# A change to a kernel

A Trainium2 kernel in Tile. Each change is traced through the code before it is run; then its result is given, and at the end why.

## The kernel

This version passes the check below. Parts that the changes do not touch are left out, as marked.

~~~python
from contextlib import ExitStack
import concourse.bass as bass
import concourse.tile as tile
from concourse import mybir
from concourse.bass import ds
from concourse.masks import make_identity
from concourse._compat import with_exitstack
F32 = mybir.dt.float32
I32 = mybir.dt.int32
AF = mybir.ActivationFunctionType
ALU = mybir.AluOpType
AX = mybir.AxisListType
PSUM = bass.MemoryType.PSUM
DRAM = bass.MemoryType.DRAM
P = 128
H, D, R, T = 8, 16, 6, 4
SC = 15
SE = SC * P
HALO = 48
FRONT = 64
BIG = 1e30
# ... lines 22 to 31 stand in the diff
    def __init__(self, ctx, tc, a):
        self.ctx, self.tc, self.nc, self.a = ctx, tc, tc.nc, a
        self.N, self.E = a["x"].shape[0], a["src"].shape[0]
        assert a["x"].shape[1] == P
        self.NT = cdiv(self.N, P)
        self.NB = cdiv(self.N, 4 * P)
        self.NC = cdiv(self.E, P)
# ... lines 39 to 44 stand in the diff
        return min(P, self.N - t * P)
    def load_rows(self, eng, t, src, shift):
        n = self.E - shift
        full = n // P
        nb, r, rem = full // P, full % P, n % P
        if nb:
            eng.dma_start(t[:, 0:nb, :], self.dview(src, shift, [[P, P], [P * P, nb], [1, P]]))
        if r:
            eng.dma_start(t[0:r, nb, :], self.dview(src, shift + nb * P * P, [[P, r], [1, P]]))
        if rem:
            eng.dma_start(t[r:r + 1, nb, 0:rem], self.dview(src, shift + full * P, [[P, 1], [1, rem]]))
    def edges(self):
        nc, tc, a = self.nc, self.tc, self.a
        E, G, CB, NC = self.E, self.G, self.CB, self.NC
        W = CB * P
        keep = self.keep
        self.idxT = keep.tile([P, W], I32, name="idxT")
        self.srcT = keep.tile([P, W], I32, name="srcT")
        self.relT = keep.tile([P, W], F32, name="relT")
        self.ewT = keep.tile([P, W], F32, name="ewT")
# ... lines 65 to 70 stand in the diff
                ti = sb.tile([P, CB, P], I32, name=nm + "i", tag="ti", bufs=2)
                nc.vector.memset(ti, int(pad))
                self.load_rows(eng, ti, src, shift)
                tf = sb.tile([P, CB, P], F32, name=nm + "f")
                nc.vector.tensor_copy(tf, ti)
                return tf
            d0 = ints(a["dst"], 0, PADV, "d0", nc.sync)
            sf = ints(a["src"], 0, 0, "sf", nc.scalar)
# ... lines 79 to 84 left out
            nc.sync.dma_start(self.dview(self.dstp, FRONT, [[P, P], [P * P, CB], [1, P]]), dS)
            fr = sb.tile([2, FRONT], F32, name="fr")
            nc.vector.memset(fr, -1e36)
            nc.sync.dma_start(self.dview(self.dstp, 0, [[FRONT + W * P, 2], [1, FRONT]]), fr)
            bl = sb.tile([1, 2, G], I32, name="bl")
            nc.scalar.dma_start(bl[:, 0, :], self.dview(a["dst"], 0, [[SE, 1], [SE, G]]))
            if G > 1:
                nc.scalar.dma_start(bl[:, 1, 0:G - 1], self.dview(a["dst"], SE - 1, [[SE, 1], [SE, G - 1]]))
            nc.scalar.dma_start(bl[:, 1, G - 1:G], self.dview(a["dst"], E - 1, [[SE, 1], [1, 1]]))
            nc.vector.tensor_copy(self.basei, bl[:, 0, :])
            bf = sb.tile([1, 2, G], F32, name="bf")
            nc.vector.tensor_copy(bf, bl)
            pb = ps.tile([P, G], F32, name="pb", tag="pb")
# ... lines 98 to 103 stand in the diff
            dT = sb.tile([P, W], F32, name="dT")
            for b in range(CB):
                pt = ps.tile([P, 4, P], F32, name="pt", tag="pt")
                for i, s in enumerate((fi, sf, d0, wf)):
                    nc.tensor.transpose(pt[:, i, :], s[:, b, :], self.ident)
                cs = slice(b * P, b * P + P)
                nc.vector.tensor_copy(self.idxT[:, cs], pt[:, 0, :])
                nc.vector.tensor_copy(self.srcT[:, cs], pt[:, 1, :])
                nc.scalar.copy(dT[:, cs], pt[:, 2, :])
                nc.scalar.copy(self.ewT[:, cs], pt[:, 3, :])
            gf = min(G, W // SC)
            nc.vector.tensor_tensor(
                self.relT[:, 0:gf * SC].rearrange("p (g c) -> p g c", c=SC),
                dT[:, 0:gf * SC].rearrange("p (g c) -> p g c", c=SC),
                base[:, 0:gf].unsqueeze(2).to_broadcast([P, gf, SC]), op=ALU.subtract)
# ... lines 119 to 124 stand in the diff
            nc.vector.tensor_sub(d1, d1, d0)
            nc.vector.tensor_reduce(sl[:, 0:1], d1, axis=AX.XY, op=ALU.min)
            nc.vector.tensor_sub(dh, dh, d0)
            nc.vector.tensor_reduce(sl[:, 1:2], dh, axis=AX.XY, op=ALU.min)
            nc.vector.tensor_scalar(sl[:, 1:2], sl[:, 1:2], -1.0, None, op0=ALU.add)
            nc.vector.tensor_tensor(sl[:, 2:3], sl[:, 0:1], sl[:, 1:2], op=ALU.min)
            pf = ps.tile([1, P], F32, name="pf", tag="pb")
            nc.tensor.transpose(pf, sl[:, 2:3], self.ident)
            lo = sb.tile([1, 3 * G + P], F32, name="lo")
            nc.vector.tensor_copy(lo[:, 3 * G:], pf)
            nc.vector.tensor_sub(lo[:, 0:G], bf[:, 0, :], bf[:, 1, :])
            nc.vector.tensor_scalar(lo[:, 0:G], lo[:, 0:G], float(P - 1), None, op0=ALU.add)
            lim = sb.tile([1, G], F32, name="lim")
# ... lines 138 to 145 left out
    def low(self, g):
        return max(0, (SE * g * self.N) // self.E - 96)
    def consts(self):
        nc, tc, a = self.nc, self.tc, self.a
        N, NT = self.N, self.NT
        keep = self.keep
        self.ident = keep.tile([P, P], F32, name="ident")
        make_identity(nc, self.ident)
        self.ones = keep.tile([P, P], F32, name="ones")
        nc.vector.memset(self.ones, 1.0)
        ii = keep.tile([P, P], I32, name="ii")
        nc.gpsimd.iota(ii, pattern=[[1, P]], base=0, channel_multiplier=0)
        self.iota = keep.tile([P, P], F32, name="iota")
        nc.vector.tensor_copy(self.iota, ii)
        ip = keep.tile([P, 1], I32, name="ip")
# ... lines 161 to 170 stand in the diff
        nc.scalar.dma_start(self.gb[:, 0, :], a["L0_gnn_ln_gamma"].partition_broadcast(P))
        nc.scalar.dma_start(self.gb[:, 1, :], a["L0_gnn_ln_beta"].partition_broadcast(P))
        self.Wl = keep.tile([P, 3, P], F32, name="Wl")
        self.bn = keep.tile([P, 3, 3], F32, name="bn")
        for l in range(3):
            nc.scalar.dma_start(self.Wl[:, l, :], a[f"L1_gnn_W{l + 1}"])
            for i, nm in enumerate(("b", "g", "be")):
                nc.scalar.dma_start(self.bn[:, l, i:i + 1], a[f"L1_gnn_{nm}{l + 1}"].unsqueeze(1))
        self.mg = keep.tile([P, NT, T], F32, name="mg")
        self.cx = keep.tile([P, NT], F32, name="cx")
        with tc.tile_pool(name="ct", bufs=1) as sb, tc.tile_pool(name="ctp", bufs=1, space=PSUM) as ps:
            ti = sb.tile([NT, P], I32, name="ti")
# ... lines 183 to 190 left out
            pt = ps.tile([P, NT], F32, name="pt")
# ... lines 192 to 203 left out
    def sort_nodes(self, sb, ps):
        nc = self.nc
        N, NT, NS = self.N, self.NT, self.NS
# ... lines 207 to 210 left out
        nc.gpsimd.affine_select(Ls, self.ones, pattern=[[1, P]], compare_op=ALU.is_ge, fill=0.0, base=-1, channel_multiplier=-1)
        Mf = M.rearrange("p k t -> p (k t)")
        cnt = ps.tile([P, T * NT], F32, name="cnt", tag="s0")
        nc.tensor.matmul(cnt, self.ones, Mf, start=True, stop=True)
# ... lines 215 to 250 left out
        nc.gpsimd.iota(ni, pattern=[[P, NT]], base=0, channel_multiplier=1)
        nf = sb.tile([P, NT], F32, name="nf")
# ... lines 253 to 270 left out
        nc.gpsimd.iota(fi, pattern=[[P, NS]], base=self.NA, channel_multiplier=1)
# ... lines 272 to 282 left out
        nc.vector.tensor_scalar(ty, ty, float(NODE), None, op0=ALU.mult)
        nc.vector.tensor_copy(self.wofs, ty)
    def weights(self, sb, ps):
# ... lines 286 to 294 left out
        for i, nm in enumerate(("rel_att", "rel_msg")):
            bd = sb.tile([P, R, P], F32, name="bd" + nm)
# ... lines 297 to 301 left out
        pr = sb.tile([P, R], F32, name="pr")
# ... lines 303 to 320 left out
    def nodes(self):
        nc, tc, a = self.nc, self.tc, self.a
        N, NT, NB = self.N, self.NT, self.NB
        self.NS = NS = (N + T * (P - 1)) // P
        rows = self.NA
        self.node = self.dram.tile([(rows + NS * P) * STRIDE], F32, name="node")
        self.node_rows = self.dview(self.node, 0, [[STRIDE, rows + NS * P], [1, STRIDE]])
        self.kv = self.dview(self.node, 0, [[2 * P, rows * (R + 1)], [1, 2 * P]])
        self.qt = self.dview(self.node, R * 2 * P, [[STRIDE, rows], [1, P]])
        with tc.tile_pool(name="nw", bufs=1) as wb:
# ... lines 331 to 334 left out
            with tc.tile_pool(name="ns", bufs=1) as sb, tc.tile_pool(name="nsp", bufs=1, space=PSUM) as ps:
# ... lines 336 to 339 left out
                n0 = N
# ... lines 341 to 345 left out
            with tc.tile_pool(name="nd", bufs=3) as sb, tc.tile_pool(name="ndp", bufs=2, space=PSUM) as ps:
                last = None
# ... lines 348 to 367 left out
                for s in range(NS):
# ... lines 369 to 376 left out
                    for i in range(4):
                        w = 4 * P if i < 3 else P
                        pr = ps.tile([P, 4 * P], F32, name="prow", tag="prow", bufs=4)
                        last = nc.tensor.matmul(pr[:, 0:w], xT, self.wc[:, ds(wo + i * 4 * P, w)], start=True, stop=True)
# ... lines 381 to 387 left out
                    for o in scs:
                        tc.declare_no_dep(sc.ins, o.ins, reason="each node's row is written once")
                    scs.append(sc)
    def rsqrt(self, pool, out, v, shape, tag):
        nc = self.nc
        pr = shape[0]
        ti = pool.tile([P] + shape[1:], I32, name=tag + "i", tag=tag + "i")[0:pr]
        t = pool.tile([P] + shape[1:], F32, name=tag + "t", tag=tag + "t")[0:pr]
        nc.vector.tensor_scalar(ti, v.bitcast(I32), 1, None, op0=ALU.logical_shift_right)
        nc.vector.tensor_scalar(out.bitcast(I32), ti, -1.0, float(0x5F3759DF), op0=ALU.mult, op1=ALU.add)
        for c in (3.0, 12.0, 768.0):
            nc.vector.tensor_mul(t, out, out)
            nc.vector.tensor_mul(t, t, v)
            nc.vector.scalar_tensor_tensor(out, t, -c, out, op0=ALU.add, op1=ALU.mult)
# ... lines 402 to 423 stand in the diff
        n0 = b * 4 * P
        nn = min(4 * P, N - n0)
        tl = list(range(4 * b, min(4 * b + 4, self.NT)))
        k = len(tl)
        cols = k * P
        cs = slice(n0, n0 + cols)
        nf = nn // P
        xr = sb.tile([P, 4, P], F32, name="exr", tag="exr")
# ... lines 432 to 491 stand in the diff
            eng.dma_start(dram[n0:n0 + nf * P, :].rearrange("(t p) f -> p t f", p=P), t[:, 0:nf, :])
        if nn % P:
            eng.dma_start(dram[n0 + nf * P:n0 + nn, :], t[0:nn % P, nf, :])
    def base_at(self, eng, g, after):
        with ExitStack() as s:
            if after is not None:
                s.enter_context(self.tc.issue_after(after.ins))
            return eng.value_load(self.basei[0:1, g:g + 1], min_val=0, max_val=self.N - 1)
# ... lines 500 to 546 stand in the diff
                    pa = st[g - 1]["ax"]
                    nc.scalar.copy(ax[:, 0, :], pa[:, SC, :])
                    nc.scalar.copy(pa[:, SC + 1, :], ax[:, 1, :])
# ... lines 550 to 561 stand in the diff
                nc.tensor.matmul(pa[0:rows, HALO + P:L], ax[:, 2:nch + 2, :].rearrange("p c h -> p (c h)"), self.ident[:, 0:HALO], start=True, stop=True)
                dd = sb.tile([SC * H, L + 1], F32, name="dd", tag="dd")
                nc.vector.tensor_sub(dd[0:rows, :], dh[0:rows, 0:L + 1], dh[0:rows, 1:L + 2])
                fw = sb.tile([SC * H, L], F32, name="fw", tag="fw")
                nc.vector.tensor_tensor_scan(fw[0:rows, :], dd[0:rows, 0:L], pa[0:rows, :], NEG, op0=ALU.add, op1=ALU.max)
                bw = sb.tile([SC * H, P + HALO], F32, name="bw", tag="bw")
                nc.vector.tensor_tensor_scan(bw[0:rows, ::-1], dd[0:rows, HALO + 1:L + 1][:, ::-1], fw[0:rows, HALO:L][:, ::-1], NEG, op0=ALU.add, op1=ALU.max)
                pT = sb.tile([SC * H, P], F32, name="pT", tag="pT")
                nc.vector.tensor_sub(pT[0:rows, :], pa[0:rows, HALO:HALO + P], bw[0:rows, 0:P])
# ... lines 571 to 612 stand in the diff
            nch = min(SC, self.NC - g * SC)
            hg = sb.tile([P, SC, P], F32, name="hg", tag="hg", bufs=4)
            for c in range(nch):
                col = g * SC + c
                nc.gpsimd.indirect_dma_start(
                    out=hg[:, c, :], out_offset=None, in_=tab,
                    in_offset=bass.IndirectOffsetOnAxis(ap=self.srcT[:, col:col + 1], axis=0))
            S = sb.tile([P, SC, P], F32, name="Sw", tag="Sw")
            for c in range(nch):
                col = g * SC + c
                last = nc.vector.tensor_scalar(S[:, c, :], self.iota, self.relT[:, col:col + 1], self.ewT[:, col:col + 1], op0=ALU.is_equal, op1=ALU.mult)
            pu = ps.tile([P, P], F32, name="pcu", tag="pcu", bufs=2)
            for c in range(nch):
                nc.tensor.matmul(pu, hg[:, c, :], S[:, c, :], start=(c == 0), stop=(c == nch - 1))
            bd = self.base_at(nc.vector, g, last)
            nc.vector.tensor_add(self.agg[:, ds(bd, P)], self.agg[:, ds(bd, P)], pu)
    def conv_layers(self, conv):
        nc, tc, a = self.nc, self.tc, self.a
# ... lines 631 to 643 stand in the diff
                for b in range(NB):
# ... lines 645 to 651 stand in the diff
                    nc.vector.bn_stats(st[:, b, :], yT[:, n0:n1])
                mv = sb.tile([P, 2], F32, name="bmv", tag="bmv")
                nc.vector.bn_aggr(mv, st)
                v = sb.tile([P, 1], F32, name="bv", tag="bv")
                r = sb.tile([P, 1], F32, name="br", tag="br")
                nc.vector.tensor_scalar(v, mv[:, 1:2], EPS, None, op0=ALU.add)
                self.rsqrt(sb, r, v, [P, 1], "b")
                nc.vector.tensor_mul(r, r, self.bn[:, l, 1:2])
                sh = sb.tile([P, 1], F32, name="bsh", tag="bsh")
                nc.vector.tensor_mul(sh, mv[:, 0:1], r)
                nc.vector.tensor_sub(sh, self.bn[:, l, 2:3], sh)
                for b in range(NB):
                    n0 = b * 4 * P
                    tl = list(range(4 * b, min(4 * b + 4, NT)))
                    k = len(tl)
                    nn = min(4 * P, N - n0)
                    n1 = n0 + nn
                    ht = sb.tile([P, 4 * P], F32, name="ht", tag="ht", bufs=3)
# ... lines 670 to 690 stand in the diff
                            nc.vector.tensor_add(rows[:, 0:nf, :], x1[:, 0:nf, :], pt[:, 0:nf, :])
                        if rem:
                            nc.vector.memset(rows[:, nf, :], 0.0)
# ... lines 694 to 700 stand in the diff
        pe = ps.tile([P, P], F32, name="peq", tag="peq")
        nc.tensor.transpose(pe, dcol.to_broadcast([P, P]), self.ident)
        eq = sb.tile([P, P], F32, name="eq", tag="eq")
        nc.vector.tensor_scalar(eq, pe, dcol, None, op0=ALU.is_equal)
        return eq
    def column(self, sb, src, i, dt, nm):
        t = sb.tile([P, 1], dt, name=nm, tag=nm)
        self.nc.vector.tensor_copy(t, src[:, ds(i, 1)])
        return t
    def rows_at(self, sb, tab, idx, w, nm):
        t = sb.tile([P, w], F32, name=nm, tag=nm)
        self.nc.gpsimd.indirect_dma_start(out=t, out_offset=None, in_=tab,
                                          in_offset=bass.IndirectOffsetOnAxis(ap=idx, axis=0))
# ... lines 714 to 716 left out
    def dst_any(self, sb):
        nc, tc = self.nc, self.tc
        W = self.CB * P
        df = sb.tile([P, W], F32, name="dfT")
        with tc.tile_pool(name="da", bufs=1) as tb, tc.tile_pool(name="dap", bufs=2, space=PSUM) as ps:
            ti = tb.tile([P, self.CB, P], I32, name="dai")
            nc.vector.memset(ti, self.N)
# ... lines 724 to 726 left out
            for b in range(self.CB):
                pt = ps.tile([P, P], F32, name="dpt", tag="dpt")
                nc.tensor.transpose(pt, tf[:, b, :], self.ident)
                nc.vector.tensor_copy(df[:, b * P:b * P + P], pt)
        return df
    def attention_any(self):
        nc, tc = self.nc, self.tc
        NC, NT = self.NC, self.NT
# ... lines 735 to 743 stand in the diff
            nc.vector.memset(ini, NEG)
            z = sb.tile([P, AW], F32, name="zac")
            nc.vector.memset(z, 0.0)
            for t in range(NT + 1):
                nc.sync.dma_start(mx[t * P:t * P + P, :], ini)
                nc.sync.dma_start(acc[t * P:t * P + P, :], z)
            with tc.For_i(0, NC, 1) as i:
                ic = self.column(sb, self.idxT, i, I32, "ic")
                dc = self.column(sb, df, i, F32, "dcf")
                di = sb.tile([P, 1], I32, name="dci")
                nc.vector.tensor_copy(di, dc)
                kv = self.rows_at(sb, self.kv, ic, 2 * P, "akv")
# ... lines 756 to 758 left out
                pr = sb.tile([P, P], F32, name="apr")
# ... lines 760 to 766 left out
                m = sb.tile([P, H], F32, name="am")
                for h in range(H):
# ... lines 769 to 773 left out
                    nc.vector.tensor_reduce(m[:, h:h + 1], sel, axis=AX.X, op=ALU.max)
                old = self.rows_at(sb, mx, di, H, "amo")
                nc.vector.tensor_tensor(m, m, old, op=ALU.max)
                self.rows_to(mx, di, m)
            with tc.For_i(0, NC, 1) as i:
                ic = self.column(sb, self.idxT, i, I32, "ic")
                dc = self.column(sb, df, i, F32, "dcf")
                ew = self.column(sb, self.ewT, i, F32, "ewc")
                di = sb.tile([P, 1], I32, name="dci")
                nc.vector.tensor_copy(di, dc)
                kv = self.rows_at(sb, self.kv, ic, 2 * P, "akv")
                av_t = sb.tile([P, H], F32, name="avt")
# ... lines 786 to 815 stand in the diff
        acc = self.dram.tile([NT * P + P, P], F32, name="cacc", tag="cacc", bufs=1)
        with tc.tile_pool(name="ca", bufs=1) as tb, tc.tile_pool(name="cap", bufs=1, space=PSUM) as tp:
            df = self.df
            for t in range(NT + 1):
                r = tb.tile([P, P], F32, name="crow", tag="crow", bufs=2)
                w = min(P, max(0, self.N - t * P))
                if w < P:
# ... lines 823 to 825 left out
                nc.sync.dma_start(acc[t * P:t * P + P, :], r)
            with tc.For_i(0, self.NC, 1) as i:
                sc = self.column(tb, self.srcT, i, I32, "csc")
                dc = self.column(tb, df, i, F32, "cdc")
                ew = self.column(tb, self.ewT, i, F32, "cew")
                di = tb.tile([P, 1], I32, name="cdi")
# ... lines 832 to 835 left out
                pu = tp.tile([P, P], F32, name="ccu")
                nc.tensor.matmul(pu, eq, hg, start=True, stop=True)
                old = self.rows_at(tb, acc, di, P, "cco")
                nc.vector.tensor_add(old, old, pu)
                self.rows_to(acc, di, old)
            for t in range(NT):
                r = tb.tile([P, P], F32, name="crow", tag="crow", bufs=2)
                nc.sync.dma_start(r, acc[t * P:t * P + P, :])
                pt = tp.tile([P, P], F32, name="cpt", tag="cpt", bufs=2)
                nc.tensor.transpose(pt, r, self.ident)
                nc.vector.tensor_copy(self.agg[:, t * P:t * P + P], pt)
    def build(self):
# ... lines 848 to 855 stand in the diff
            self.tabs.append(self.dram.tile([self.N, P], F32, name=f"tab{l}"))
        self.consts()
        self.nodes()
        ok = nc.values_load(self.flag[0:1, 0:1], min_val=0, max_val=1)
        with tc.If(ok > 0) as cmp:
            self.attention_fast()
            self.conv_layers(self.conv_fast)
# ... lines 863 to 891 left out
~~~

## The check

Each version is built for the chip and then run in the instruction-level simulator with its race detector on. The run must end, and the outputs must be finite and agree with the reference within bounds. A version can fail by a data race, a semaphore race, a deadlock, NaN or inf, wrong values, a read of memory that it has not written, or a refusal by the build. The simulator fills memory that was never written with NaN and refuses most reads of bytes that still belong to an earlier tile. Tile gives a tile its slot at its first write; tiles of one tag take their slots in the order in which the code first writes them, while other ready work may be reordered; a deadlock over slots is found when the kernel is built. The race detector takes semaphore waits and drains, with what follows from them, as order. Queue order serves between TensorE's matmuls and transposes, except in the row-tile case below; on another engine it does not order a compute instruction's write after an earlier compute instruction's read, whatever the distance. It also counts as data races, when nothing orders them, two engines on one PSUM bank and 32-partition quadrant, reads included; two matmuls from different row tiles of one tiling mode into one bank and quadrant; and two Pool instructions in which different Q7 cores both read or both write the same 16 partitions, the cores being counted from each operand's start partition. A wait on an engine's compute instruction covers its earlier compute instructions. Most reads of SBUF or PSUM bytes last written under another tensor's name are refused, padding included.

## Change 1, to the kernel above

~~~diff
--- before.py
+++ after.py
@@ -22,10 +22,9 @@
 NEG = -3.0e38
 PADV = 16384.0
 EPS = 1e-5
-DC = 32
 NODE = R * 2 * P + P
 STRIDE = (R + 1) * 2 * P
-AW = P + DC + 1
+AW = P + H + 1
 def cdiv(a, b):
     return -(-a // b)
 class Gnn:
@@ -39,6 +38,7 @@
         self.CB = cdiv(self.NC, P)
         self.G = cdiv(self.NC, SC)
         self.NA = self.NT * P + P
+        assert self.NC - (self.G - 1) * SC > 1
     def dview(self, ap, off, dims):
         return bass.AP(tensor=ap.tensor, offset=ap.offset + off, ap=dims)
     def tile_rows(self, t):
@@ -65,6 +65,8 @@
         self.dstp = self.dram.tile([FRONT + W * P + FRONT], F32, name="dstp")
         self.basei = keep.tile([1, G], I32, name="basei")
         self.basepS = keep.tile([P, G], F32, name="basepS")
+        self.carry = keep.tile([P, G], F32, name="carry")
+        self.nrelT = keep.tile([P, W], F32, name="nrelT")
         self.flag = keep.tile([1, 1], I32, name="flag")
         with tc.tile_pool(name="eg", bufs=1) as sb, tc.tile_pool(name="egp", bufs=2, space=PSUM) as ps:
             def ints(src, shift, pad, nm, eng):
@@ -98,6 +100,8 @@
             nc.tensor.matmul(pb, self.ones[0:1, :], bf[:, 0, :], start=True, stop=True)
             base = sb.tile([P, G], F32, name="base")
             nc.vector.tensor_copy(base, pb)
+            nc.vector.tensor_sub(self.carry[:, 1:G], base[:, 1:G], base[:, 0:G - 1])
+            nc.vector.tensor_scalar(self.carry[:, 1:G], self.carry[:, 1:G], self.iotap, None, op0=ALU.is_equal)
             nc.vector.tensor_scalar(self.basepS, base, self.iotap, BIG, op0=ALU.add, op1=ALU.mult)
             fi = sb.tile([P, CB, P], F32, name="fi")
             nc.vector.scalar_tensor_tensor(fi, sf, float(R + 1), ef, op0=ALU.mult, op1=ALU.add)
@@ -119,6 +123,7 @@
             if gf * SC < W:
                 rest = slice(gf * SC, W)
                 nc.vector.tensor_scalar(self.relT[:, rest], dT[:, rest], base[:, G - 1:G], None, op0=ALU.subtract)
+            nc.vector.tensor_scalar(self.nrelT, self.relT, -1.0, None, op0=ALU.mult)
             d1 = ints(a["dst"], 1, PADV, "d1", nc.sync)
             dh = ints(a["dst"], HALO, 2 * PADV, "dh", nc.scalar)
             sl = sb.tile([P, 3], F32, name="sl")
@@ -161,10 +166,6 @@
         nc.gpsimd.iota(ip, pattern=[[0, 1]], base=0, channel_multiplier=1)
         self.iotap = keep.tile([P, 1], F32, name="iotap")
         nc.vector.tensor_copy(self.iotap, ip)
-        self.Ex = keep.tile([H, P], F32, name="Ex")
-        nc.vector.memset(self.Ex, 1.0)
-        nc.gpsimd.affine_select(self.Ex, self.Ex, pattern=[[1, P]], compare_op=ALU.is_ge, fill=0.0, base=0, channel_multiplier=-D)
-        nc.gpsimd.affine_select(self.Ex, self.Ex, pattern=[[-1, P]], compare_op=ALU.is_ge, fill=0.0, base=D - 1, channel_multiplier=D)
         self.Wa = keep.tile([P, T, P], F32, name="Wa")
         nc.scalar.dma_start(self.Wa, a["L0_gnn_Wa"].rearrange("t i o -> i t o"))
         self.gb = keep.tile([P, 2, P], F32, name="gb")
@@ -402,22 +403,25 @@
         nc.vector.tensor_scalar(out, out, -1.0 / 8192, None, op0=ALU.mult)
     def aggr(self, pool, mv, src, n, tag):
         nc = self.nc
+        st = pool.tile([P, 4, 6], F32, name=tag + "st", tag=tag + "st")
         for i in range(n):
-            st = pool.tile([P, 6], F32, name=tag + "st", tag=tag + "st")
-            nc.vector.bn_stats(st, src[:, i, :])
-            nc.vector.bn_aggr(mv[:, i, :], st)
-    def norm(self, pool, out, src, n, tag):
+            nc.vector.bn_stats(st[:, i, :], src[:, i, :])
+        for i in range(n):
+            nc.vector.bn_aggr(mv[:, i, :], st[:, i, :])
+    def stats(self, pool, src, n, tag):
         nc = self.nc
         mv = pool.tile([P, 4, 2], F32, name=tag + "mv", tag=tag + "mv")
         self.aggr(pool, mv, src, n, tag)
         v = pool.tile([P, 4], F32, name=tag + "v", tag=tag + "v")
         r = pool.tile([P, 4], F32, name=tag + "r", tag=tag + "r")
         nc.vector.tensor_scalar(v[:, 0:n], mv[:, 0:n, 1], EPS, None, op0=ALU.add)
-        self.rsqrt(pool, r[:, 0:n], v[:, 0:n], [P, 4][0:1] + [n], tag)
+        self.rsqrt(pool, r[:, 0:n], v[:, 0:n], [P, n], tag)
         b = pool.tile([P, 4], F32, name=tag + "b", tag=tag + "b")
         nc.vector.scalar_tensor_tensor(b[:, 0:n], mv[:, 0:n, 0], -1.0, r[:, 0:n], op0=ALU.mult, op1=ALU.mult)
+        return r, b
+    def scaled(self, out, src, r, b, n):
         for i in range(n):
-            nc.scalar.activation(out[:, i, :], src[:, i, :], AF.Identity, bias=b[:, i:i + 1], scale=r[:, i:i + 1])
+            self.nc.scalar.activation(out[:, i, :], src[:, i, :], AF.Identity, bias=b[:, i:i + 1], scale=r[:, i:i + 1])
     def epilogue(self, b, sb, ps):
         nc, a = self.nc, self.a
         N = self.N
@@ -432,60 +436,65 @@
         if nf:
             nc.sync.dma_start(xr[:, 0:nf, :], a["x"][n0:n0 + nf * P, :].rearrange("(t p) f -> p t f", p=P))
         if nn % P:
-            nc.vector.memset(xr[:, nf, :], 0.0)
+            nc.gpsimd.memset(xr[:, nf, :], 0.0)
             nc.sync.dma_start(xr[0:nn % P, nf, :], a["x"][n0 + nf * P:n0 + nn, :])
-        rd = sb.tile([H, 4 * P], F32, name="rd", tag="rd")
-        nc.vector.tensor_scalar(rd[:, 0:cols], self.den[0:H, cs], 1e-9, None, op0=ALU.max)
-        nc.vector.reciprocal(rd[:, 0:cols], rd[:, 0:cols])
+        ar = sb.tile([P, 4, AW], F32, name="ar", tag="ar")
+        nc.sync.dma_start(ar[:, 0:k, :], self.acc[n0:n0 + cols, :].rearrange("(t p) f -> p t f", p=P))
+        yield
+        rd = sb.tile([P, 4, H], F32, name="rd", tag="rd")
+        nc.vector.tensor_scalar(rd[:, 0:k, :], ar[:, 0:k, P:P + H], 1e-9, None, op0=ALU.max)
+        nc.vector.reciprocal(rd[:, 0:k, :], rd[:, 0:k, :])
+        am = ar[:, 0:k, 0:P].rearrange("p t (h d) -> p t h d", d=D)
+        nc.vector.tensor_tensor(am, am, rd[:, 0:k, :].unsqueeze(3).to_broadcast([P, k, H, D]), op=ALU.mult)
+        dg = sb.tile([P, 4], F32, name="dg", tag="dg")
+        dq = sb.tile([P, 4], F32, name="dq", tag="dq")
+        dr = sb.tile([P, 4], F32, name="dr", tag="dr")
+        dc = sb.tile([P, 4], F32, name="dc", tag="dc", bufs=2)
+        nc.vector.tensor_scalar(dg[:, 0:k], ar[:, 0:k, P + H], 1.0, None, op0=ALU.add)
+        nc.vector.tensor_scalar(dq[:, 0:k], dg[:, 0:k], 1e-30, None, op0=ALU.max)
+        self.rsqrt(sb, dr[:, 0:k], dq[:, 0:k], [P, k], "dq")
+        nc.vector.scalar_tensor_tensor(dc[:, 0:k], dg[:, 0:k], 0.0, dr[:, 0:k], op0=ALU.is_gt, op1=ALU.mult)
+        yield
         pe = ps.tile([P, 4 * P], F32, name="pe", tag="ep")
-        nc.tensor.matmul(pe[:, 0:cols], self.Ex, rd[:, 0:cols], start=True, stop=True)
+        for i in range(k):
+            nc.tensor.transpose(pe[:, i * P:i * P + P], ar[:, i, 0:P], self.ident)
         hT = sb.tile([P, 4 * P], F32, name="hT", tag="hT")
-        nc.vector.tensor_mul(hT[:, 0:cols], self.agg[:, cs], pe[:, 0:cols])
-        dg = self.den[DC:DC + 1, cs]
-        dq = sb.tile([P, 4 * P], F32, name="dq", tag="dq")[DC:DC + 1, 0:cols]
-        dr = sb.tile([P, 4 * P], F32, name="dr", tag="dr")[DC:DC + 1, 0:cols]
-        dp = sb.tile([P, 4 * P], F32, name="dp", tag="dp")[DC:DC + 1, 0:cols]
-        di = sb.tile([P, 4 * P], I32, name="di", tag="di")[DC:DC + 1, 0:cols]
-        nc.vector.tensor_scalar(dg, dg, 1.0, None, op0=ALU.add)
-        nc.vector.tensor_scalar(dq, dg, 1e-30, None, op0=ALU.max)
-        nc.vector.tensor_scalar(di, dq.bitcast(I32), 1, None, op0=ALU.logical_shift_right)
-        nc.vector.tensor_scalar(dr.bitcast(I32), di, -1.0, float(0x5F3759DF), op0=ALU.mult, op1=ALU.add)
-        for _ in range(3):
-            nc.vector.tensor_mul(dp, dr, dr)
-            nc.vector.tensor_mul(dp, dp, dq)
-            nc.vector.tensor_scalar(dp, dp, -0.5, 1.5, op0=ALU.mult, op1=ALU.add)
-            nc.vector.tensor_mul(dr, dr, dp)
-        nc.vector.scalar_tensor_tensor(dg, dg, 0.0, dr, op0=ALU.is_gt, op1=ALU.mult)
-        pd = ps.tile([P, 4], F32, name="pd", tag="ep")
-        for i in range(k):
-            nc.tensor.matmul(pd[:, i:i + 1], self.den[DC:DC + 1, n0 + i * P:n0 + i * P + P], self.ones[DC:DC + 1, 0:1], start=True, stop=True)
-        dc = sb.tile([P, 4], F32, name="dc", tag="dc")
-        nc.vector.tensor_copy(dc[:, 0:k], pd[:, 0:k])
+        nc.scalar.copy(hT[:, 0:cols], pe[:, 0:cols])
+        pd = ps.tile([4, P], F32, name="pd", tag="ep")
+        nc.tensor.transpose(pd[0:k, :], dc[:, 0:k], self.ident)
+        dw = sb.tile([4, P], F32, name="dw", tag="dw")
+        nc.scalar.copy(dw[0:k, :], pd[0:k, :])
+        nc.sync.dma_start(self.dinvd[n0:n0 + cols].rearrange("(t p) -> t p", p=P), dw[0:k, :])
         y = sb.tile([P, 4, P], F32, name="y", tag="y")
+        for i, t in enumerate(tl):
+            nc.scalar.activation(y[:, i, :], xr[:, i, :], AF.Copy, scale=self.cx[:, t:t + 1])
+        yield
         for i, t in enumerate(tl):
             po = ps.tile([P, T, P], F32, name="po", tag="ep")
             nc.tensor.matmul(po.rearrange("p t f -> p (t f)"), hT[:, i * P:i * P + P], self.Wa.rearrange("p t f -> p (t f)"), start=True, stop=True)
-            nc.scalar.activation(y[:, i, :], xr[:, i, :], AF.Copy, scale=self.cx[:, t:t + 1])
             for j in range(T):
                 nc.vector.scalar_tensor_tensor(y[:, i, :], po[:, j, :], self.mg[:, t, j:j + 1], y[:, i, :], op0=ALU.mult, op1=ALU.add)
-        z = sb.tile([P, 4, P], F32, name="z", tag="z")
-        self.norm(sb, z, y, k, "n1")
+            if i == 1:
+                yield
+        yield
+        z = y
+        r, bb = self.stats(sb, y, k, "n1")
+        yield
+        self.scaled(z, y, r, bb, k)
+        yield
         g = self.gb[:, 0, :].unsqueeze(1).to_broadcast([P, k, P])
         bt = self.gb[:, 1, :].unsqueeze(1).to_broadcast([P, k, P])
         nc.vector.tensor_tensor(z[:, 0:k, :], z[:, 0:k, :], g, op=ALU.mult)
         nc.vector.tensor_tensor(z[:, 0:k, :], z[:, 0:k, :], bt, op=ALU.add)
         nc.vector.tensor_tensor(z[:, 0:k, :], z[:, 0:k, :], xr[:, 0:k, :], op=ALU.add)
-        x1 = sb.tile([P, 4, P], F32, name="x1", tag="x1")
-        self.norm(sb, x1, z, k, "n2")
-        hs = sb.tile([P, 4, P], F32, name="hs", tag="hs")
-        for i in range(k):
-            nc.scalar.activation(hs[:, i, :], x1[:, i, :], AF.Copy, scale=dc[:, i:i + 1])
+        r, bb = self.stats(sb, z, k, "n2")
+        yield
+        x1 = ar[:, :, 0:P]
+        self.scaled(x1, z, r, bb, k)
+        for i, t in enumerate(tl):
+            nc.scalar.activation(self.hsr[:, t, :], x1[:, i, :], AF.Copy, scale=dc[:, i:i + 1])
         self.store_rows(nc.sync, self.x1d, n0, x1, nn)
-        self.store_rows(nc.sync, self.tabs[0], n0, hs, nn)
-        ph = ps.tile([P, 4 * P], F32, name="ph", tag="ep")
-        for i in range(k):
-            nc.tensor.transpose(ph[:, i * P:i * P + P], hs[:, i, :], self.ident)
-        nc.scalar.copy(self.agg[:, cs], ph[:, 0:cols])
+        self.store_rows(nc.sync, self.tabs[0], n0, self.hsr[:, tl[0]:tl[0] + k, :], nn)
     def store_rows(self, eng, dram, n0, t, nn):
         nf = nn // P
         if nf:
@@ -500,47 +509,49 @@
     def attention_fast(self):
         nc, tc = self.nc, self.tc
         G = self.G
-        nc.vector.memset(self.agg, 0.0)
-        nc.gpsimd.memset(self.den, 0.0)
         with tc.tile_pool(name="at", bufs=2) as sb, tc.tile_pool(name="ep", bufs=1) as eb, \
                 tc.tile_pool(name="atp", bufs=1, space=PSUM) as ps, tc.tile_pool(name="epp", bufs=2, space=PSUM) as eps:
-            ub = []
-            for i in range(2):
-                u = eb.tile([P, AW], F32, name=f"u{i}", tag=f"u{i}")
-                nc.vector.memset(u[:, P + H:P + DC], 0.0)
-                ub.append(u)
+            z0 = eb.tile([P, AW], F32, name="z0", tag="z0")
+            nc.gpsimd.memset(z0, 0.0)
+            n0 = self.low(G - 1)
+            while n0 < self.NA:
+                n = min(P, self.NA - n0)
+                nc.sync.dma_start(self.acc[n0:n0 + n, :], z0[0:n, :])
+                n0 += n
             st = {}
+            KW = 2 * P + H + 1
             def load(g):
                 nch = min(SC, self.NC - g * SC)
-                kv = sb.tile([P, SC, 2 * P], F32, name="kvt", tag="kvt", bufs=3)
+                kv = sb.tile([P, SC, KW], F32, name="kvt", tag="kvt", bufs=4)
                 for c in range(nch):
                     col = g * SC + c
                     nc.gpsimd.indirect_dma_start(
-                        out=kv[:, c, :], out_offset=None, in_=self.kv,
+                        out=kv[:, c, 0:2 * P], out_offset=None, in_=self.kv,
                         in_offset=bass.IndirectOffsetOnAxis(ap=self.idxT[:, col:col + 1], axis=0))
                 bq = self.base_at(nc.sync, g, st.get("dma"))
                 qw = sb.tile([P, P], F32, name="qw", tag="qw", bufs=3)
                 nc.sync.dma_start(qw, self.qt[ds(bq, P), :])
                 dbc = sb.tile([P, SE], F32, name="dbc", tag="dbc")
                 ne = nch * P
-                nc.scalar.dma_start(dbc[:, 0:ne], self.dstp[FRONT + g * SE:FRONT + g * SE + ne].partition_broadcast(P))
+                nc.sync.dma_start(dbc[:, 0:ne], self.dstp[FRONT + g * SE:FRONT + g * SE + ne].partition_broadcast(P))
                 dh = sb.tile([SC * H, P + 2 * HALO + 2], F32, name="dh", tag="dh", bufs=3)
                 st["dma"] = nc.sync.dma_start(dh[0:nch * H, :], self.dview(self.dstp, FRONT + g * SE - HALO - 1, [[P, nch], [0, H], [1, P + 2 * HALO + 2]]))
+                nc.scalar.copy(kv[:, 0:nch, 2 * P + H], self.ewT[:, g * SC:g * SC + nch])
                 st[g] = dict(nch=nch, kv=kv, qw=qw, dbc=dbc, dh=dh)
             def scores(g):
                 s = st[g]
-                nch, ne = s["nch"], s["nch"] * P
-                ST = s["dbc"]
-                nc.vector.tensor_scalar(ST[:, 0:ne], s["dbc"][:, 0:ne], self.basepS[:, g:g + 1], None, op0=ALU.is_equal)
-                pr = sb.tile([P, SC, P], F32, name="prod", tag="prod", bufs=1)
+                nch, ne, kv, ST = s["nch"], s["nch"] * P, s["kv"], s["dbc"]
+                nc.vector.tensor_scalar(ST[:, 0:ne], ST[:, 0:ne], self.basepS[:, g:g + 1], None, op0=ALU.is_equal)
+                ax = sb.tile([P, SC + 2, H], F32, name="ax", tag="ax", bufs=3)
                 for c0 in range(0, nch, 4):
                     k = min(4, nch - c0)
                     pq = ps.tile([P, 4, P], F32, name="pqe", tag="pqe", bufs=2)
                     for i in range(k):
                         nc.tensor.matmul(pq[:, i, :], ST[:, (c0 + i) * P:(c0 + i + 1) * P], s["qw"], start=True, stop=True)
-                    nc.vector.tensor_tensor(pr[:, c0:c0 + k, :], s["kv"][:, c0:c0 + k, 0:P], pq[:, 0:k, :], op=ALU.mult)
-                ax = sb.tile([P, SC + 2, H], F32, name="ax", tag="ax", bufs=3)
-                nc.vector.tensor_reduce(ax[:, 1:1 + nch, :], pr[:, 0:nch, :].rearrange("p c (h d) -> p c h d", d=D), axis=AX.X, op=ALU.add)
+                    nc.vector.tensor_tensor(kv[:, c0:c0 + k, 0:P], kv[:, c0:c0 + k, 0:P], pq[:, 0:k, :], op=ALU.mult)
+                for c0, c1 in ((0, min(8, nch)), (8, nch)):
+                    if c1 > c0:
+                        nc.vector.tensor_reduce(ax[:, 1 + c0:1 + c1, :], kv[:, c0:c1, 0:P].rearrange("p c (h d) -> p c h d", d=D), axis=AX.X, op=ALU.add)
                 if g == 0:
                     nc.gpsimd.memset(ax[:, 0, :], 0.0)
                 else:
@@ -550,12 +561,18 @@
                 if g == G - 1:
                     nc.gpsimd.memset(ax[:, nch + 1, :], 0.0)
                 s["ax"] = ax
-            def gather(g):
+            def weigh(g):
                 s = st[g]
-                nch = s["nch"]
+                nch, kv = s["nch"], s["kv"]
                 rows = nch * H
                 ax, dh = s["ax"], s["dh"]
                 L = P + 2 * HALO
+                S = sb.tile([P, SC, P], F32, name="S", tag="S")
+                for c in range(nch):
+                    col = g * SC + c
+                    nc.scalar.activation(S[:, c, :], self.iota, AF.Abs, bias=self.nrelT[:, col:col + 1])
+                nc.scalar.activation(S[:, 0:nch, :], S[:, 0:nch, :], AF.Relu, bias=self.ones[:, 0:1], scale=-1.0)
+                s["S"] = S
                 pa = ps.tile([SC * H, L], F32, name="pa", tag="pa")
                 nc.tensor.matmul(pa[0:rows, 0:HALO], ax[:, 0:nch, :].rearrange("p c h -> p (c h)"), self.ident[:, P - HALO:P], start=True, stop=True)
                 nc.tensor.transpose(pa[0:rows, HALO:HALO + P], ax[:, 1:nch + 1, :].rearrange("p c h -> p (c h)"), self.ident)
@@ -571,42 +588,44 @@
                 nc.scalar.activation(pT[0:rows, :], pT[0:rows, :], AF.Exp)
                 pp = ps.tile([P, SC * H], F32, name="pp", tag="pp")
                 nc.tensor.transpose(pp[:, 0:rows], pT[0:rows, :], self.ident[0:rows, 0:rows])
-                W = P + H + 1
-                PM = sb.tile([P, SC, W], F32, name="PM", tag="PM")
                 p3 = pp[:, 0:rows].rearrange("p (c h) -> p c h", h=H)
-                nc.scalar.copy(PM[:, 0:nch, P:P + H], p3)
-                nc.scalar.copy(PM[:, 0:nch, P + H], self.ewT[:, g * SC:g * SC + nch])
-                nc.vector.tensor_tensor(
-                    PM[:, 0:nch, 0:P].rearrange("p c (h d) -> p c h d", d=D),
-                    s["kv"][:, 0:nch, P:2 * P].rearrange("p c (h d) -> p c h d", d=D),
-                    p3.unsqueeze(3).to_broadcast([P, nch, H, D]), op=ALU.mult)
-                S = sb.tile([P, SC, P], F32, name="S", tag="S", bufs=1)
-                last = nc.vector.tensor_tensor(S[:, 0:nch, :], self.iota.unsqueeze(1).to_broadcast([P, nch, P]),
-                                        self.relT[:, g * SC:g * SC + nch].unsqueeze(2).to_broadcast([P, nch, P]), op=ALU.is_equal)
-                pu = ps.tile([P, W], F32, name="pu", tag="pu")
+                nc.scalar.copy(kv[:, 0:nch, 2 * P:2 * P + H], p3)
+                for c0, c1 in ((0, min(8, nch)), (8, nch)):
+                    if c1 > c0:
+                        v = kv[:, c0:c1, P:2 * P].rearrange("p c (h d) -> p c h d", d=D)
+                        nc.vector.tensor_tensor(v, v, p3[:, c0:c1, :].unsqueeze(3).to_broadcast([P, c1 - c0, H, D]), op=ALU.mult)
+            def scatter(g):
+                s = st[g]
+                nch, kv, S = s["nch"], s["kv"], s["S"]
+                pu = ps.tile([P, AW], F32, name="pu", tag="pu")
                 for c in range(nch):
-                    nc.tensor.matmul(pu, S[:, c, :], PM[:, c, :], start=(c == 0), stop=(c == nch - 1))
-                u = ub[g % 2]
-                nc.scalar.copy(u[:, 0:P + H], pu[:, 0:P + H])
-                nc.scalar.copy(u[:, P + DC:AW], pu[:, P + H:W])
-                put = ps.tile([P, 2, P], F32, name="put", tag="put")
-                nc.tensor.transpose(put[:, 0, :], u[:, 0:P], self.ident)
-                nc.tensor.transpose(put[0:DC + 1, 1, :], u[:, P:AW], self.ident)
-                bd = self.base_at(nc.vector, g, last)
-                nc.vector.tensor_add(self.agg[:, ds(bd, P)], self.agg[:, ds(bd, P)], put[:, 0, :])
-                nc.vector.tensor_add(self.den[:, ds(bd, P)], self.den[:, ds(bd, P)], put[0:DC + 1, 1, :])
+                    if g and c == nch - 1:
+                        nc.tensor.matmul(pu[0:1, :], self.carry[:, g:g + 1], st[g - 1]["u"], start=False, stop=False)
+                    nc.tensor.matmul(pu, S[:, c, :], kv[:, c, P:KW], start=(c == 0), stop=(c == nch - 1))
+                u = s["u"] = sb.tile([P, AW], F32, name="u", tag="u", bufs=3)
+                nc.scalar.copy(u, pu)
+                ba = self.base_at(nc.sync, g, st.get("out", st["dma"]))
+                st["out"] = nc.sync.dma_start(self.acc[ds(ba, P), :], u)
                 st.pop(g - 1, None)
-            done = 0
-            for g in range(G + 1):
+            done, run = 0, []
+            for g in range(G + 2):
                 if g < G:
                     load(g)
                     scores(g)
-                if g >= 1:
-                    gather(g - 1)
-                    fin = self.N if g == G else self.low(g)
-                    while done < self.NB and min((done + 1) * 4 * P, self.N) <= fin:
-                        self.epilogue(done, eb, eps)
-                        done += 1
+                if 1 <= g <= G:
+                    weigh(g - 1)
+                if g >= 2:
+                    scatter(g - 2)
+                fin = self.N if g == G + 1 else self.low(max(0, g - 1))
+                while done < self.NB and min((done + 1) * 4 * P, self.N) <= fin:
+                    run.append(self.epilogue(done, eb, eps))
+                    done += 1
+                for _ in range(2):
+                    if run and next(run[0], run) is run:
+                        run.pop(0)
+            for e in run:
+                for _ in e:
+                    pass
     def conv_fast(self, tab, sb, ps):
         nc = self.nc
         for g in range(self.G):
@@ -631,13 +650,19 @@
         N, NB, NT = self.N, self.NB, self.NT
         with tc.tile_pool(name="cv", bufs=2) as sb, tc.tile_pool(name="cvk", bufs=1) as kb, \
                 tc.tile_pool(name="cvp", bufs=2, space=PSUM) as ps:
-            dinv = kb.tile([P, NT * P], F32, name="dinv")
+            agg = self.agg = kb.tile([P, self.NA], F32, name="agg")
+            nc.gpsimd.memset(agg[:, NT * P:], 0.0)
+            yT = agg
             for b in range(NB):
-                n0, n1 = b * 4 * P, min((b + 1) * 4 * P, NT * P)
-                pd = ps.tile([P, 4 * P], F32, name="pdv", tag="pb")
-                nc.tensor.matmul(pd[:, 0:n1 - n0], self.ones[DC:DC + 1, :], self.den[DC:DC + 1, n0:n1], start=True, stop=True)
-                nc.scalar.copy(dinv[:, n0:n1], pd[:, 0:n1 - n0])
-            yT = kb.tile([P, NT * P], F32, name="yT")
+                k = min(4, NT - 4 * b)
+                pd = ps.tile([P, 4, P], F32, name="pdv", tag="pb")
+                for i in range(k):
+                    nc.tensor.transpose(pd[:, i, :], self.hsr[:, 4 * b + i, :], self.ident)
+                nc.scalar.copy(agg[:, b * 4 * P:(b * 4 + k) * P], pd[:, 0:k, :].rearrange("p t f -> p (t f)"))
+            def dinv(n0, n1):
+                d = sb.tile([P, 4 * P], F32, name="dv", tag="dv", bufs=3)
+                nc.scalar.dma_start(d[:, 0:n1 - n0], self.dinvd[n0:n1].partition_broadcast(P))
+                return d[:, 0:n1 - n0]
             for l in range(3):
                 conv(self.tabs[l], sb, ps)
                 st = kb.tile([P, NB, 6], F32, name="bst", tag="bst")
@@ -645,7 +670,7 @@
                     n0, n1 = b * 4 * P, min((b + 1) * 4 * P, N)
                     w = n1 - n0
                     z = sb.tile([P, 4 * P], F32, name="cz", tag="cz")
-                    nc.vector.tensor_mul(z[:, 0:w], self.agg[:, n0:n1], dinv[:, n0:n1])
+                    nc.vector.tensor_mul(z[:, 0:w], agg[:, n0:n1], dinv(n0, n1))
                     py = ps.tile([P, 4 * P], F32, name="py", tag="pb")
                     nc.tensor.matmul(py[:, 0:w], self.Wl[:, l, :], z[:, 0:w], start=True, stop=True)
                     nc.scalar.activation(yT[:, n0:n1], py[:, 0:w], AF.Identity, bias=self.bn[:, l, 0:1])
@@ -670,21 +695,22 @@
                     nc.scalar.activation(ht[:, 0:nn], yT[:, n0:n1], AF.Relu if l < 2 else AF.Identity, bias=sh, scale=r)
                     src = ht
                     if l < 2:
-                        nc.vector.tensor_mul(self.agg[:, n0:n1], ht[:, 0:nn], dinv[:, n0:n1])
-                        src = self.agg[:, n0:n1]
+                        nc.vector.tensor_mul(agg[:, n0:n1], ht[:, 0:nn], dinv(n0, n1))
+                        src = agg[:, n0:n1]
                     pt = ps.tile([P, 4, P], F32, name="ptt", tag="pt")
                     for i in range(k):
                         w = min(P, nn - i * P)
                         nc.tensor.transpose(pt[0:w, i, :], src[:, i * P:i * P + w], self.ident)
                     nf, rem = nn // P, nn % P
-                    rows = sb.tile([P, 4, P], F32, name="rows", tag="rows", bufs=3)
                     if l < 2:
+                        rows = self.hsr[:, 4 * b:4 * b + k, :]
                         if nf:
                             nc.scalar.copy(rows[:, 0:nf, :], pt[:, 0:nf, :])
                         if rem:
                             nc.scalar.copy(rows[0:rem, nf, :], pt[0:rem, nf, :])
                         self.store_rows(nc.sync, self.tabs[l + 1], n0, rows, nn)
                     else:
+                        rows = sb.tile([P, 4, P], F32, name="rows", tag="rows", bufs=3)
                         x1 = sb.tile([P, 4, P], F32, name="fx1", tag="fx1", bufs=3)
                         if nf:
                             nc.sync.dma_start(x1[:, 0:nf, :], self.x1d[n0:n0 + nf * P, :].rearrange("(t p) f -> p t f", p=P))
@@ -694,7 +720,8 @@
                             nc.sync.dma_start(x1[0:rem, nf, :], self.x1d[n0 + nf * P:n1, :])
                             nc.vector.tensor_add(rows[0:rem, nf, :], x1[0:rem, nf, :], pt[0:rem, nf, :])
                         o = sb.tile([P, 4, P], F32, name="fo", tag="fo", bufs=3)
-                        self.norm(sb, o, rows, k, "nf")
+                        r3, b3 = self.stats(sb, rows, k, "nf")
+                        self.scaled(o, rows, r3, b3, k)
                         self.store_rows(nc.sync, a["out"], n0, o, nn)
     def chunk_eq(self, sb, ps, dcol):
         nc = self.nc
@@ -735,9 +762,7 @@
         NR = NT * P + P
         mx = self.dram.tile([NR, H], F32, name="mx")
         av = self.dram.tile([NC * P, H], F32, name="av")
-        acc = self.dram.tile([NR, AW], F32, name="acc")
-        nc.vector.memset(self.agg, 0.0)
-        nc.vector.memset(self.den, 0.0)
+        acc = self.acc
         with tc.tile_pool(name="an", bufs=1) as sb, tc.tile_pool(name="anp", bufs=1, space=PSUM) as ps:
             df = self.df
             ini = sb.tile([P, H], F32, name="ini")
@@ -786,30 +811,22 @@
                 nc.sync.dma_start(av_t, av[ds(i * P, P), :])
                 m = self.rows_at(sb, mx, di, H, "amo")
                 pm = sb.tile([P, AW], F32, name="apm")
-                nc.vector.memset(pm, 0.0)
                 p = pm[:, P:P + H]
                 nc.vector.tensor_sub(p, av_t, m)
                 nc.scalar.activation(p, p, AF.Exp)
                 nc.vector.tensor_tensor(pm[:, 0:P].rearrange("p (h d) -> p h d", d=D), kv[:, P:2 * P].rearrange("p (h d) -> p h d", d=D),
                                         p.unsqueeze(2).to_broadcast([P, H, D]), op=ALU.mult)
-                nc.vector.tensor_copy(pm[:, P + DC:AW], ew)
+                nc.vector.tensor_copy(pm[:, P + H:AW], ew)
                 eq = self.chunk_eq(sb, ps, dc)
                 pu = ps.tile([P, AW], F32, name="apu")
                 nc.tensor.matmul(pu, eq, pm, start=True, stop=True)
                 old = self.rows_at(sb, acc, di, AW, "aco")
                 nc.vector.tensor_add(old, old, pu)
                 self.rows_to(acc, di, old)
-            for t in range(NT):
-                r = sb.tile([P, AW], F32, name="arow", tag="arow", bufs=2)
-                nc.sync.dma_start(r, acc[t * P:t * P + P, :])
-                pt = ps.tile([P, 2, P], F32, name="apt", tag="apt", bufs=2)
-                nc.tensor.transpose(pt[:, 0, :], r[:, 0:P], self.ident)
-                nc.tensor.transpose(pt[0:DC + 1, 1, :], r[:, P:AW], self.ident)
-                nc.vector.tensor_copy(self.agg[:, t * P:t * P + P], pt[:, 0, :])
-                nc.vector.tensor_copy(self.den[:, t * P:t * P + P], pt[0:DC + 1, 1, :])
         with tc.tile_pool(name="ep", bufs=1) as eb, tc.tile_pool(name="epp", bufs=2, space=PSUM) as eps:
             for b in range(self.NB):
-                self.epilogue(b, eb, eps)
+                for _ in self.epilogue(b, eb, eps):
+                    pass
     def conv_any(self, tab, sb, ps):
         nc, tc = self.nc, self.tc
         NT = self.NT
@@ -848,8 +865,9 @@
         ctx, tc, nc = self.ctx, self.tc, self.nc
         self.keep = ctx.enter_context(tc.tile_pool(name="keep", bufs=1))
         self.dram = ctx.enter_context(tc.tile_pool(name="dram", bufs=1, space=DRAM))
-        self.agg = self.keep.tile([P, self.NA], F32, name="agg")
-        self.den = self.keep.tile([DC + 1, self.NA], F32, name="den")
+        self.hsr = self.keep.tile([P, self.NT, P], F32, name="hsr")
+        self.acc = self.dram.tile([self.NA, AW], F32, name="acc")
+        self.dinvd = self.dram.tile([self.NT * P], F32, name="dinvd")
         self.x1d = self.dram.tile([self.N, P], F32, name="x1d")
         self.tabs = []
         for l in range(3):
~~~

### Trace

1. The hunks, in order.
- Constants: `DC` goes, `AW` = 137; an assert that the last group has more than one chunk.
- `edges`: new `keep` tiles `carry` (columns 1:G written) and `nrelT`.
- `consts`: `Ex` goes.
- `aggr`, `stats`, `scaled`: `st` becomes [P,4,6]; `norm` is split.
- `epilogue`: a generator; reads DRAM `acc` into `ar`, writes `dinvd` and `hsr`; `z` is `y`, `x1` lies in `ar`; PSUM tag `ep`.
- `attention_fast`: partial zero fill of `acc`; `kvt` 265 wide, bufs 4; `S` from ScalarE, bufs 2; carry matmul into `pu[0:1]`; `u` bufs 3; stores to `acc[ds(ba, P)]`; loop to G+2.
- `conv_layers`: `agg` moves into `cvk`, `yT = agg`, `dinv` by DMA, `rows` in `hsr`.
- `attention_any`: uses `self.acc`; transposes removed.
- `build`: `hsr`, `acc`, `dinvd` replace `agg`, `den`.

2. Is every row of `acc` written before `ar` reads it? The fill covers `low(G - 1)` to `NA`. Group g stores rows base_g to base_g+127 in full. The flag terms `bf[:, 0, :] - bf[:, 1, :] + 127` keep a group's last destination inside its window, and base_{g+1} is the destination of the next sorted edge. A hole below `low(G-1)` needs a node with no incoming edge at row 0 or just past a window's end. With 1920 edges in at most 128 nodes, a node averages 15 edges or more. The input sizes are not printed, so this stays a data-dependent possibility. The last block reads up to NT·128, below `NA`, inside the fill. A store ends at most at row N-1+127, also below `NA`.

3. Does overwriting lose a node that straddles two groups? `carry[p, g]` is 1 where p = base_g − base_{g−1}. `matmul(pu[0:1, :], self.carry[:, g:g + 1], st[g - 1]["u"], start=False)` adds row p of the previous `u` to row 0. With bases 0 and 119, row 119 of u_0 joins row 0 of group 1, and the store at 119 replaces the partial. Rows of u_0 beyond 119 are zero and are rightly replaced. At g = 0 `if g and` skips the matmul, so column 0 of `carry` is never read.

4. Does the carry matmul add or overwrite? The Trainium skill (PSUM — Partial Sum Buffer) states that a matmul without the first flag adds where the written-bit is set. Chunk 0 runs with `start=True` over all 128 partitions and 137 columns. The carry comes at c = nch−1, and the assert gives nch ≥ 2, so the bits are set. It contracts over 128 partitions from partition 0, like its neighbours, so no second row tile enters the bank.

5. Are the stores ordered? Windows g−1 and g overlap, and the fill overlaps the last windows. The Trainium skill (DMA: Bandwidth & Descriptors) says a shared queue does not order DMA writes. The order must come from Tile's write-after-write tracking on the tile `acc`. In `nodes`, `tc.declare_no_dep(...)` had to be written to remove such an edge between scatters, and no such call stands here, so the edges stay.

6. The loop by hand. Trip 0: load 0, scores 0. Trip 1: load 1, scores 1, weigh 0. Trip 2: load 2, scores 2, weigh 1, scatter 0. Trip G+1: scatter G−1, `fin = N`.
- `kvt`: three live in 4 slots.
- `S`: S(g−1) needs the slot of S(g−3), freed by the scatter of trip g−1.
- `u`: two live in 3.
- `st.pop(g - 1)` follows the last use of `st[g - 1]["u"]`.
- After trip g the groups up to g−2 are stored and `fin = low(g - 1)`: the old relation, shifted by one. The `lim` test behind `low` is left out.
- Only `run[0]` advances, so the bufs=1 tags of `eb` serve one epilogue at a time, and a late start only reads `acc` later. No slot cycle arises.

7. Space. PSUM: `pqe` 2, `pa` 1 (896 B), `pp` 1, `pu` 1 (548 B), `ep` 2: seven banks of eight. SBUF: `kvt` grows from 3×15360 to 4×15900 B, +17520; `S` +7680; `u` about +550; `prod` −7680; `PM` −16440; `hs`, `x1`, `z`, `rd` and four 2 KiB degree tiles go. `keep` trades two tiles of NA·4 B and `Ex` for `hsr` at NT·512 B plus `nrelT` and `carry`. In `cvk`, `agg` replaces `dinv` and `yT`. The total cannot be formed; the direction is downward.

8. Columns of `kv`. 0:256 come from the gathers, 256:264 from `nc.scalar.copy(..., p3)`, 264 from `ewT`. The matmul reads `kv[:, c, P:KW]`, 137 columns, all written for c < nch: values, weights, edge weight, as the epilogue reads them at `P:P + H` and `P + H`. The reduce halves (0,8) and (8,15) fill `ax[:, 1:16]`; for nch ≤ 8 the second is skipped.

9. `S` is Relu(1 − |iota − rel|): 1 at equality, 0 at integer distance 1 or more. Padding edges carry `PADV` minus the base and give 0. Both biases are fp32 [P,1] pointers in SBUF, and `nrelT` is written over all W columns.

10. Epilogue values. Does `rsqrt` overflow at the 1e-30 floor? The iterates are y, −2y, 16y with y = 1e15; the largest square is 2.56e32, finite. Padding rows of `ar` are zero: 0·1e9 = 0 and degree 1. `pd[0:k]` transposes [128,k], and `dinvd[n0:n0 + cols]` fills all NT·128 entries over the blocks. `ar[:, :, 0:P]` is rewritten as `x1` after the transposes read it, under the same tile name, so Tile orders it. `hsr[:, t, :]` is written on all 128 partitions for every t.

11. `yT = agg`. Block b reads `agg[:, n0:n1]` into `z`, then writes the same columns; blocks are disjoint, and `conv` precedes them. The second loop reads `yT` into `ht` before `agg` takes `ht * dinv`. Columns 0:NT·128 come from the `hsr` transposes and the rest from the memset, so `ds(bd, P)` meets no unwritten byte. `rows` in `hsr` is stored only where just written.

12. The new Pool memsets (`z0`, `xr`, `agg`) write SBUF from partition 0, so each core keeps its own 16 partitions. In `attention_any`, `pm` is fully written without its memset: 0:128, 128:136, 136. Its zero loop covers NT+1 tiles, which is `NA` rows. Whether the left-out lines still name `DC`, `den` or `Ex` cannot be seen.

13. Weighing. No fault is certain on the printed lines. The possible ones, in order: a build refusal over a leftover name or a new operand form; an unwritten `acc` row from an edgeless node at a window gap (step 2). The riskiest new access is the overlapping store `nc.sync.dma_start(self.acc[ds(ba, P), :], u)`, closed by the tracked dependency on `acc` and by the carry matmul behind the assert. The version is expected to pass.

Verdict before the run: it passes the check (chance of passing: 66 in 100).

### Result

The version passed the check.

## Why change 1 passed

A near version read memory that it had not written, or went out of bounds:

~~~text
RuntimeError: Attempt to read data for sbuf tensor agg_12798 (id: 1150) accessed memory that's potentially conflicting with
  - u_12378 (line 605, id: 1076)
~~~

From that version to this one:

~~~diff
--- before.py
+++ after.py
@@ -652,4 +652,5 @@
                 tc.tile_pool(name="cvp", bufs=2, space=PSUM) as ps:
             agg = self.agg = kb.tile([P, self.NA], F32, name="agg")
+            nc.gpsimd.memset(agg[:, NT * P:], 0.0)
             yT = agg
             for b in range(NB):
~~~

The version holds because every column of the new `agg` tile is written under its own name before `conv_fast` reads it. The change moves `agg` into `cvk` and drops `nc.vector.memset(self.agg, 0.0)`, which cleared all `NA` columns in the passing kernel. The copies from the `hsr` transposes fill columns 0 to NT·128 − 1 and no further.

`nc.vector.tensor_add(self.agg[:, ds(bd, P)], self.agg[:, ds(bd, P)], pu)` reads 128 columns from `bd`, which `base_at` allows up to N − 1. A late window can therefore pass column NT·128. The line `nc.gpsimd.memset(agg[:, NT * P:], 0.0)` covers those last 128 columns.

The near version lacks that line alone. Its message refuses a read of `agg_12798` over bytes that conflict with `u_12378`, the tile of the closed pool `at`, whose space `agg` took over. The message does not name the reader; it is likely that `tensor_add`. The rule is the check's, and the message shows a case of it: most reads of bytes last written under another tile's name are refused.

On a chip (not run) the stale tail would likely stay harmless, since no printed line carries columns from NT·128 upward into an output.

The trace in hindsight. Step 11 decided it: it traced both writers of `agg` and named the memset as the cover for `ds(bd, P)`. Step 13 ranked the `acc` stores as riskiest and omitted this access.

One figure in step 7 is false: "`u` about +550". Two tiles of 161·4 = 644 B became three of 137·4 = 548 B, so 1644 − 1288 = +356. The same step counts `rd` among the tiles that go, but `rd` stays, shrunk from 2048 B to 4·8·4 = 128 B, and the step leaves out the new `ar` (2192 B), `z0` (548 B) and `dw` (512 B).

Step 5 inferred Tile's ordering of the `acc` stores from `declare_no_dep`, a guess; step 6 rested on the left-out `lim` test. The pass settles the leftover names of step 12, the space total and the store order in this run. It settles the `acc` gap of step 2 for these inputs alone.

To carry over. When a tile moves into a later pool and loses its full memset, list the columns that each new writer covers. Compare them with the furthest column that a register-offset window such as `ds(bd, P)` can read, padding included.
